# A change to a kernel

A Trainium2 kernel in Tile. Each change is traced through the code before it is run; then its result is given, and at the end why.

## The inputs

The reference program's inputs, by name, type and shape:

~~~text
x: float32 [625, 512]
src: int32 [20625]
dst: int32 [20625]
edge_type_2: int32 [20625]
L0_gnn_basis1: float32 [30, 512, 512]
L0_gnn_att1: float32 [2, 30]
L0_gnn_gate_w1: float32 [2, 512, 1]
L0_gnn_root1: float32 [512, 512]
L0_gnn_bias1: float32 [512]
L0_gnn_basis2: float32 [30, 512, 512]
L0_gnn_att2: float32 [2, 30]
L0_gnn_gate_w2: float32 [2, 512, 1]
L0_gnn_root2: float32 [512, 512]
L0_gnn_bias2: float32 [512]
L0_mix_W_qkv: float32 [512, 1536]
L0_mix_W_out: float32 [512, 512]
L0_mix_b_out: float32 [512]
L0_ffn_Wr: float32 [512, 8]
L0_ffn_br: float32 [8]
L0_ffn_W1: float32 [8, 512, 512]
L0_ffn_b1: float32 [8, 512]
L0_ffn_W2: float32 [8, 512, 512]
L0_ffn_b2: float32 [8, 512]
L1_gnn_W1: float32 [512, 128]
L1_gnn_b1: float32 [128]
L1_gnn_a1s: float32 [128]
L1_gnn_a1d: float32 [128]
L1_gnn_Wsk1: float32 [512, 128]
L1_gnn_bsk1: float32 [128]
L1_gnn_g1: float32 [128]
L1_gnn_be1: float32 [128]
L1_gnn_Wh1: float32 [16, 128, 512]
L1_gnn_bh1: float32 [16, 512]
L1_gnn_Wh2: float32 [16, 512, 128]
L1_gnn_bh2: float32 [16, 128]
L1_gnn_Wsk2: float32 [128, 1024]
L1_gnn_bsk2: float32 [1024]
L1_gnn_W2: float32 [128, 1024]
L1_gnn_b2: float32 [1024]
L1_gnn_a2s: float32 [1024]
L1_gnn_a2d: float32 [1024]
L1_gnn_g2: float32 [1024]
L1_gnn_be2: float32 [1024]
L1_gnn_Wsk3: float32 [1024, 512]
L1_gnn_bsk3: float32 [512]
L1_gnn_W3: float32 [1024, 512]
L1_gnn_b3: float32 [512]
L1_gnn_a3s: float32 [512]
L1_gnn_a3d: float32 [512]
L1_gnn_g3: float32 [512]
L1_gnn_be3: float32 [512]
L1_mix_Wq: float32 [512, 512]
L1_mix_Wkv: float32 [1024, 512]
L1_ffn_Wg: float32 [512, 8]
L1_ffn_W1: float32 [8, 512, 128]
L1_ffn_b1: float32 [8, 128]
L1_ffn_W2: float32 [8, 128, 512]
L1_ffn_b2: float32 [8, 512]
~~~

## The kernel

This version passes the check below. Parts that the changes do not touch are left out, as marked.

~~~python
from contextlib import ExitStack
import concourse.bass as bass
import concourse.tile as tile
from concourse import mybir
from concourse.masks import make_identity, make_upper_triangular
from concourse._compat import with_exitstack
F32 = mybir.dt.float32
F16 = mybir.dt.float16
BF = mybir.dt.bfloat16
I32 = mybir.dt.int32
AF = mybir.ActivationFunctionType
OP = mybir.AluOpType
AX = mybir.AxisListType
PSUM = bass.MemoryType.PSUM
N = 625
P = 125
NT = 5
D = 512
KD = 4
NE = 165
ODG = 11
NW = 626
PACK = 4096
GROUP = 28
NB = 30
# ... lines 26 to 31 stand in the diff
def cols(t):
    return slice(t * P, (t + 1) * P)
def ks(k):
    return slice(k * 128, (k + 1) * 128)
@with_exitstack
def kernel_body(ctx: ExitStack, tc: tile.TileContext, A, out: bass.AP):
    nc = tc.nc
    const = ctx.enter_context(tc.tile_pool(name="const", bufs=1))
    w8 = ctx.enter_context(tc.tile_pool(name="w8", bufs=4, side="right"))
    small = ctx.enter_context(tc.tile_pool(name="small", bufs=3))
    x = const.tile([P, NT, D], F32, name="x")
    xv = const.tile([P, NT, 4 * 129], F32, name="xn")
    xn = xv[:, :, :D]
    xnT = const.tile([128, KD, N], F32, name="xnT")
    cnt0 = const.tile([P, NT, N], F32, name="cnt0")
    cnt1 = const.tile([P, NT, N], F32, name="cnt1")
    ident = const.tile([128, 128], F32, name="ident")
    make_identity(nc, ident)
    eps5 = const.tile([128, 1], F32, name="eps5")
# ... lines 51 to 57 stand in the diff
        turn[0] += 1
        if scalar_only[0] or turn[0] % 2:
            nc.scalar.copy(dst, src)
        else:
            nc.vector.tensor_copy(dst, src)
    def load_w(src, name="w"):
        k = src.shape[0] // 128
        t = w8.tile([128, k, src.shape[1]], F32, tag="w", name=name)
        nc.sync.dma_start(t, src.rearrange("(k p) m -> p k m", p=128))
        return t
    def load_small(pool, src, name):
        t = pool.tile(list(src.shape), F32, name=name)
        nc.sync.dma_start(t, src)
        return t
    def load_row(pool, src, name, p=P):
        t = pool.tile([p, src.shape[0]], F32, name=name)
        nc.sync.dma_start(t, src.partition_broadcast(p))
        return t
    def load_row_sum(pool, a, b, name):
        t = load_row(pool, a, name)
        u = load_row(pool, b, name + "_b")
        nc.gpsimd.tensor_add(t, t, u)
        return t
    def layernorm(src, width, dst, g=None, be=None, leaky=False, tiles=range(NT)):
        for t in tiles:
            n = (width + BANK - 1) // BANK
            w = width // n
            st = small.tile([P, n, 6], F32, name="ln_st")
            for i in range(n):
                nc.vector.bn_stats(st[:, i, :], src(t)[:, i * w:(i + 1) * w])
            mv = small.tile([P, 2], F32, name="ln_mv")
            nc.vector.bn_aggr(mv, st)
            sd = small.tile([P, 1], F32, name="ln_sd")
            nc.scalar.activation(sd, mv[:, 1:2], AF.Sqrt, bias=eps5[:P])
            rs = small.tile([P, 1], F32, name="ln_rs")
            nc.vector.reciprocal(rs, sd)
            d = dst(t)
            if g is None:
                nc.vector.tensor_scalar(d, src(t), mv[:, 0:1], rs, op0=OP.subtract, op1=OP.mult)
            else:
                nc.vector.scalar_tensor_tensor(d, src(t), mv[:, 0:1], g, op0=OP.subtract, op1=OP.mult)
                nc.vector.scalar_tensor_tensor(d, d, rs, be, op0=OP.mult, op1=OP.add)
            if leaky:
                nc.vector.scalar_tensor_tensor(d, d, 0.2, d, op0=OP.mult, op1=OP.max)
    def transpose_rows(psum, src, dst, t, k0=0):
        n = src.shape[1] // 128
        pt = psum.tile([128, n, 128], F32, name="ps1")
        for k in range(n):
            nc.tensor.transpose(pt[:, k, :P], src[:, ks(k)], ident[:P, :P])
        evac(dst[:, k0:k0 + n, cols(t)], pt[:, :, :P])
    def mm_nodes(ps, pairs):
        m = pairs[0][0].shape[1]
        for lo, hi in ((0, BANK), (BANK, N)):
            for i, (l, r) in enumerate(pairs):
                nc.tensor.matmul(ps[:m, lo:hi], l, r[:, lo:hi], start=(i == 0),
                                 stop=(i == len(pairs) - 1))
    def mm(ps, pairs):
        for i, (l, r) in enumerate(pairs):
            nc.tensor.matmul(ps, l, r, start=(i == 0), stop=(i == len(pairs) - 1))
    def feature_map(ps, dst, pool, p, **kw):
        n = dst.shape[-1]
# ... lines 119 to 121 left out
        nc.vector.scalar_tensor_tensor(dst, ps, 0.0, e[:p, :n], op0=OP.max, op1=OP.add)
    esrc = ctx.enter_context(ExitStack())
    wpool = esrc.enter_context(tc.tile_pool(name="wmix", bufs=1))
    keep = esrc.enter_context(tc.tile_pool(name="keepA", bufs=2))
    featA = esrc.enter_context(tc.tile_pool(name="featA", bufs=1))
    basis_pool = esrc.enter_context(tc.tile_pool(name="basis", bufs=3))
    stage_pool = esrc.enter_context(tc.tile_pool(name="stage", bufs=2))
    rowsA = esrc.enter_context(tc.tile_pool(name="rowsA", bufs=1))
    adj = ExitStack()
    epool = adj.enter_context(tc.tile_pool(name="edges", bufs=1))
    ohp = adj.enter_context(tc.tile_pool(name="onehot", bufs=9))
    dec = adj.enter_context(tc.tile_pool(name="decode", bufs=1))
    aps = adj.enter_context(tc.tile_pool(name="adj_ps", bufs=1, space=PSUM))
    early2 = adj.enter_context(tc.tile_pool(name="ps2a", bufs=1, space=PSUM))
    early1 = adj.enter_context(tc.tile_pool(name="ps1a", bufs=2, space=PSUM))
    mps = adj.enter_context(tc.tile_pool(name="mix_ps", bufs=2, space=PSUM))
    banks = [early2, early1, lambda: mps.tile([128, D], F32, name="mix")]
    def two_banks():
        return banks[0].tile([128, 2 * BANK], F32, name="ps2")
    def one_bank():
        return banks[1].tile([128, BANK], F32, name="ps1")
    def mix_bank():
        return banks[2]()
    edges_i = epool.tile([P, 3, NE], I32, name="edges_i")
    for i, n in enumerate(("dst", "src", "edge_type_2")):
        for p in (slice(0, 112), slice(112, P)):
            nc.sync.dma_start(edges_i[p, (1, 0, 2)[i], :], A[n].rearrange("(p c) -> p c", p=P)[p])
    for p in (slice(0, 112), slice(112, P)):
# ... lines 150 to 161 left out
    nc.gpsimd.iota(iota_i, pattern=[[1, NW]], base=0, channel_multiplier=0)
    iota = epool.tile([P, NW], F16, name="iota")
# ... lines 164 to 193 left out
    def decode_fields(main, tail):
# ... lines 195 to 197 left out
        mx = dec.tile([P, 2], F32, name="vmax")
# ... lines 199 to 203 left out
        for k in range(10):
            part = dec.tile([P, NW], I32, name="part", bufs=3)
            nc.vector.tensor_scalar(part, vi, 2 * k, 3, op0=OP.arith_shift_right, op1=OP.bitwise_and)
            nc.scalar.activation((cnt1 if k % 2 else cnt0)[:, k // 2, :], part[:, :N], AF.Copy,
                                 accum_out=sums[:, k:k + 1])
# ... lines 209 to 212 left out
    def not_counts(tot):
        ps = one_bank()
        nc.tensor.matmul(ps[:1, :1], ones, tot, start=True, stop=True)
        flag = const.tile([1, 1], I32, name="flag")
        nc.vector.tensor_scalar(flag, ps[:1, :1], float(P * NE), None, op0=OP.not_equal)
        return flag
    def count_any():
        for t in range(NT):
# ... lines 221 to 223 left out
            while c0 < NE:
# ... lines 225 to 227 left out
                for c in range(c0, c1):
                    od = ohp.tile([P, 128], BF, name="od", bufs=1)
                    nc.vector.tensor_scalar(od, iota[:, :128], dt_[:, c:c + 1], None, op0=OP.is_equal)
                    os_ = ohp.tile([P, NW], BF, name="os")
                    nc.vector.tensor_scalar(os_, iota, edges[:, 0, c:c + 1], edges[:, 2, c:c + 1],
                                            op0=OP.is_equal, op1=OP.mult)
                    nc.tensor.matmul(main, od, os_[:, :BANK], start=c == c0, stop=c == c1 - 1)
                    nc.tensor.matmul(tail, od, os_[:, BANK:], start=c == c0, stop=c == c1 - 1)
                vi = dec.tile([P, NW], I32, name="vi")
                nc.scalar.copy(vi[:, :BANK], main[:P])
                nc.scalar.copy(vi[:, BANK:], tail[:P])
                for dst, op, arg in ((cnt1, OP.arith_shift_right, 12), (cnt0, OP.bitwise_and, PACK - 1)):
                    part = dec.tile([P, NW], I32, name="part", bufs=3)
                    nc.vector.tensor_single_scalar(part, vi, arg, op)
                    if c0 == 0:
                        nc.vector.tensor_copy(dst[:, t, :], part[:, :N])
                    else:
                        nc.vector.tensor_add(dst[:, t, :], dst[:, t, :], part[:, :N])
                c0 = c1
    def mix_bases_1(wpool):
        w = wpool.tile([128, 2, KD * D], F32, name="wmix")
        src = A["L0_gnn_basis1"].rearrange("b (i c) o -> i b c o", c=BROWS)
        acc = [None]
        def step(q):
# ... lines 252 to 254 left out
            bt = basis_pool.tile([128, KD, D], F32, name="basis")
            for j in range(4):
                nc.sync.dma_start(bt[:k, j, :], src[i0 + j, b0:b0 + n])
# ... lines 258 to 262 left out
            if g == 1:
                sg = stage_pool.tile([128, D], F32, name="stage")
                nc.scalar.copy(sg, acc[0])
                for j in range(4):
                    k, p0 = (i0 + j) // 16, 8 * ((i0 + j) % 16)
                    nc.gpsimd.dma_start(w[p0:p0 + 8, :, k * D:(k + 1) * D], sg[32 * j:32 * j + 16, :])
        return w, [lambda q=q: step(q) for q in range(32)]
    def mix_bases_2(wpool):
        w = wpool.tile([128, 2, KD * D], F32, name="wmix")
        for b in range(NB):
            bt = basis_pool.tile([128, KD, D], F32, name="basis")
            nc.sync.dma_start(bt, A["L0_gnn_basis2"][b].rearrange("(k p) o -> p k o", p=128))
            bf = bt.rearrange("p k o -> p (k o)")
            for r in range(2):
# ... lines 277 to 279 left out
                else:
                    nc.vector.scalar_tensor_tensor(w[:, r, :], bf, c, w[:, r, :], op0=OP.mult, op1=OP.add)
        return w
    def nodes_tile(pool, name):
        return pool.tile([P, NT, D], F32, tag="a", name=name)
# ... lines 285 to 288 left out
    def key_value_sums(kvb, kphi, v, p):
        ps = one_bank()
        mm(ps[:, :129], [(kphi[:, t, ks(p)], v[:, t, 129 * p:129 * p + 129]) for t in range(NT)])
        for j in range(2):
            h = slice(64 * j, 64 * j + 64)
            nc.vector.tensor_copy(kvb[h, p, h], ps[h, h])
            nc.vector.tensor_copy(kvb[h, p, 128 + j:129 + j], ps[h, 128:129])
    def mixed_values(r, z, qT, kvb, t, times=None):
        ps = two_banks()
        for p in range(4):
            c = BANK * (p // 2) + 130 * (p % 2)
            mm(ps[:P, c:c + 130], [(qT[:, p, cols(t)], kvb[:, p, :])])
# ... lines 301 to 305 left out
            nc.vector.tensor_scalar_mul(z, z, times)
        for b in range(2):
            nc.vector.tensor_mul(r[:, 256 * b:256 * b + 256].rearrange("p (i j e) -> p i j e", i=2, j=2),
                                 o[:, b, :, :128].rearrange("p i (j e) -> p i j e", e=64),
                                 z4[:, b, :, :, None].to_broadcast([P, 2, 2, 64]))
# ... lines 311 to 317 stand in the diff
        mm(ps[:P], [(xnT[:, k, cols(t)], wk[:, k, :]) for k in range(KD)])
        feature_map(ps[:P], kphi[:, t, :D], dec, P, tag="part", bufs=3)
    def value(t):
        ps = one_bank()
        mm(ps[:P], [(xnT[:, k, cols(t)], wv[:, k, :]) for k in range(KD)])
# ... lines 323 to 325 left out
    def query(m):
        ps = two_banks()
        mm_nodes(ps, [(wq[:, k, ks(m)], xnT[:, k, :]) for k in range(KD)])
# ... lines 329 to 336 left out
    for n in BGROUPS:
        k = BROWS * n
        pick = rowsA.tile([NB, 128], F32, name="att_pick")
        nc.vector.tensor_copy(pick[:, :k].rearrange("p (b c) -> p b c", b=n),
                              ident[:NB, b0:b0 + n, None].to_broadcast([NB, n, BROWS]))
        ps = one_bank()
        nc.tensor.matmul(ps[:k, :2], pick[:, :k], attT, start=True, stop=True)
        mask = rowsA.tile([128, BROWS], F32, name="att_mask", bufs=2)
        nc.vector.tensor_reduce(mask[:k], ident[:k, :k].rearrange("p (b c) -> p c b", b=n), AX.X, OP.add)
# ... lines 346 to 349 left out
        att1.append(a)
        b0 += n
    gwp = []
    for i in range(2):
# ... lines 354 to 356 left out
        gwp.append(g)
    strips = rowsA.tile([128, 2], F32, name="strips")
    nc.vector.tensor_reduce(strips, ident.rearrange("p (k c) -> p c k", k=4)[:, 0:2, :], AX.X, OP.add)
    wm1, steps = mix_bases_1(wpool)
    def mix(n=1):
        for step in steps[:n]:
            step()
# ... lines 364 to 368 left out
    layernorm(lambda t: x[:, t, :], D, lambda t: xn[:, t, :])
    count_group(2)
    for t in range(NT):
        transpose_rows(early1, xn[:, t, :], xnT, t)
    for g in range(2, NE // ODG):
# ... lines 374 to 382 left out
        for _ in range(0 if g == 2 else 2 if g in (5, 8) else 1):
# ... lines 384 to 386 left out
    for p in range(4):
        key_value_sums(kvb, kphi, v, p)
        mix(p % 2)
    flag = not_counts(tot)
    in_order.__exit__(None, None, None)
    again = nc.values_load(flag, min_val=0, max_val=1)
    with tc.If(again > 0):
        count_any()
    adj.close()
# ... lines 396 to 401 stand in the diff
    in_order = tc.manual_schedule(engines={mybir.EngineType.PE})
    in_order.__enter__()
    bias1 = load_row(tmpA, A["L0_gnn_bias1"], "bias1")
    root2 = load_w(A["L0_gnn_root2"], "root2")
    wout = load_w(A["L0_mix_W_out"], "wout")
    def gate_sums(psg, layer, t):
        ps = one_bank()
        for k in range(KD):
            nc.tensor.matmul(ps[32 * k:32 * k + 32, :P], gwp[layer - 1][:, k, :], xnT[:, k, cols(t)],
# ... lines 411 to 413 left out
        return lambda: mm(psg[:P, 2 * t:2 * t + 2], [(g, strips)])
# ... lines 415 to 418 left out
    def aggregated(layer, gate, between=lambda: None):
        yT = []
        for r, cnt in ((0, cnt0), (1, cnt1)):
            gx = nodes_tile(act, f"gx{layer}_{r}")
            for t in range(NT):
                nc.scalar.activation(gx[:, t, :], xn[:, t, :], AF.Copy, scale=gate[:, t, r:r + 1])
            y = keep.tile([128, KD, N], F32, tag="a", name=f"yT{layer}_{r}")
            for m in range(KD):
                ps = two_banks()
                mm_nodes(ps, [(gx[:, t, ks(m)], cnt[:, t, :]) for t in range(NT)])
                evac(y[:, m, :], ps[:, :N])
                between()
            yT.append(y)
        return yT
    def dense(ps, pairs, first, last):
        for i, (l, r) in enumerate(pairs):
            nc.tensor.matmul(ps[:P], l, r, start=first and i == 0, stop=last and i == len(pairs) - 1)
    def relation_pairs(yT, wm, t):
        return [(yT[r][:, k, cols(t)], wm[:, r, k * D:(k + 1) * D]) for r in range(2) for k in range(KD)]
    psg = one_bank()
    waiting = None
    for t in range(NT):
        late = gate_sums(psg, 1, t)
        if waiting:
            waiting()
        waiting = late
# ... lines 445 to 449 left out
    for t in range(NT):
        r = attn[:, t, :]
        z = small.tile([P, 8], F32, name="z")
        mixed_values(r, z, qT, kvb, t)
        if waiting:
            waiting()
        waiting = lambda r=r, t=t: transpose_rows(ps1, r, qT, t)
# ... lines 457 to 461 left out
    for n in ("L0_gnn_bias2", "L0_mix_b_out"):
        row = stage_pool.tile([128, D], F32, name="stage")
# ... lines 464 to 467 left out
    psg = one_bank()
    sums = []
    for t in range(NT):
        ps = one_bank()
        dense(ps, [(xnT[:, k, cols(t)], root[:, k, :]) for k in range(KD)], True, False)
        if t:
            transpose_rows(ps1, xn[:, t - 1, :], xnT, t - 1)
        dense(ps, relation_pairs(yT1, wm1, t), False, True)
        with tc.high_priority(offset=400):
            nc.vector.tensor_add(xn[:, t, :], ps[:P], bias1)
            nc.scalar.activation(xn[:, t, :], xn[:, t, :], AF.Relu)
        if sums:
            sums.pop()()
        if t:
            sums.append(gate_sums(psg, 2, t - 1))
    def own_pairs(t):
        return ([(xnT[:, k, cols(t)], root2[:, k, :]) for k in range(KD)]
                + [(attnT[:, k, cols(t)], wout[:, k, :]) for k in range(KD)])
    begun = {0: one_bank()}
    dense(begun[0], own_pairs(0), True, False)
    transpose_rows(ps1, xn[:, 4, :], xnT, 4)
    begun[1] = one_bank()
# ... lines 490 to 492 left out
    gate = gates_of(psg)
    yT2 = aggregated(2, gate)
    xd = tc.dram_tile([(8 + EXTRA) * 128, D], F32, name="xd")
    yd = tc.dram_tile([(8 + EXTRA) * 128, D], F32, name="yd")
    zero = stage_pool.tile([128, D], F32, name="stage")
# ... lines 498 to 522 stand in the diff
        nc.sync.dma_start(t, w[e].rearrange("(k p) m -> p k m", p=128))
        return t
    def load_expert(i, e):
        pool = w8 if i % 6 < 2 else wexp
# ... lines 527 to 534 stand in the diff
            dense(ps, own_pairs(t), True, False)
        if t > 1:
            routed(t - 2)
        dense(ps, relation_pairs(yT2, wm2, t), False, True)
        with tc.high_priority(offset=400):
            nc.vector.tensor_add(x[:, t, :], x[:, t, :], ps[:P])
            layernorm(lambda t: x[:, t, :], D, lambda t: xn[:, t, :], tiles=[t])
# ... lines 542 to 549 stand in the diff
    def norm_and_transpose():
        layernorm(lambda t: x[:, t, :], D, lambda t: xn[:, t, :])
        for t in range(NT):
            transpose_rows(ps1, xn[:, t, :], xnT, t)
    def softmax8(pool, ps, bias=None):
        lg = pool.tile([P, NT, 8], F32, name="lg")
        if bias is None:
            nc.vector.tensor_copy(lg, ps)
        else:
            nc.vector.tensor_add(lg, ps, bias)
        mx = pool.tile([P, NT], F32, name="mx")
        nc.vector.tensor_reduce(mx, lg, AX.X, OP.max)
        nc.vector.tensor_sub(lg, lg, mx[:, :, None].to_broadcast([P, NT, 8]))
        nc.scalar.activation(lg, lg, AF.Exp)
        sm = pool.tile([P, NT], F32, name="sm")
        nc.vector.tensor_reduce(sm, lg, AX.X, OP.add)
        nc.vector.reciprocal(sm, sm)
        nc.vector.tensor_mul(lg, lg, sm[:, :, None].to_broadcast([P, NT, 8]))
        return lg
    def router(pool, wr, bias=None):
        ps = one_bank()
        for t in range(NT):
            mm(ps[:P, 8 * t:8 * t + 8], [(xnT[:, k, cols(t)], wr[:, 8 * k:8 * k + 8]) for k in range(KD)])
        return softmax8(pool, ps[:P, :8 * NT].rearrange("p (t e) -> p t e", e=8), bias)
    for t in range(NT):
        nc.gpsimd.tensor_add(cnt0[:, t, :], cnt0[:, t, :], cnt1[:, t, :])
# ... lines 576 to 606 stand in the diff
        nc.vector.tensor_scalar(xe, n_e, 128.0, None, op0=OP.is_gt)
        for k in range(2, EXTRA + 1):
            nc.vector.scalar_tensor_tensor(xe, n_e, 128.0 * k, xe, op0=OP.is_gt, op1=OP.add)
        ends = [rows.tile([P, 8], F32, name=f"ends{i}") for i in range(3)]
        cur = xe
        for i, sh in enumerate((1, 2, 4)):
            nc.vector.tensor_copy(ends[i][:, :sh], cur[:, :sh])
            nc.vector.tensor_add(ends[i][:, sh:], cur[:, sh:], cur[:, :8 - sh])
# ... lines 615 to 621 stand in the diff
        pr = rows.tile([P, NT, 8], F32, name="pr")
        nc.vector.tensor_mul(pr, oh, first[:, None, :].to_broadcast([P, NT, 8]))
        nc.vector.tensor_reduce(lo, pr, AX.X, OP.add)
# ... lines 625 to 634 stand in the diff
                                    blocks[:1, :, None].to_broadcast([1, EXTRA, 8]), OP.is_le)
            eid = rows.tile([1, EXTRA], F32, name="eid")
            nc.vector.tensor_reduce(eid, done, AX.X, OP.add)
            eid_i = rows.tile([1, EXTRA], I32, name="eid_i")
            nc.vector.tensor_scalar(eid_i, eid, 7.0, None, op0=OP.min)
            more = rows.tile([1, 1], I32, name="more")
            nc.vector.tensor_scalar(more, cur[:1, 7:8], float(SURE), None, op0=OP.is_gt)
            nc.vector.tensor_sub(lg, lg, mx[:, :, None].to_broadcast([P, NT, 8]))
            nc.scalar.activation(lg, lg, AF.Exp)
            top = rows.tile([P, NT], F32, name="top")
            nc.vector.tensor_reduce(top, lg, AX.X, OP.add)
            nc.vector.reciprocal(top, top)
            return eid_i, more, top
        scatters = []
        for t in range(NT):
            sc = nc.gpsimd.indirect_dma_start(
                out=xd, out_offset=bass.IndirectOffsetOnAxis(ap=slot[:, t:t + 1], axis=0),
                in_=xn[:, t, :], in_offset=None)
            for other in scatters:
                tc.declare_no_dep(sc.ins, other.ins, reason="no slot is used twice")
# ... lines 655 to 667 stand in the diff
                bias = b1[:, 4 * i:4 * i + 4]
                nc.sync.dma_start(brow, A["L0_ffn_b2"][i].partition_broadcast(128))
            else:
                e = nc.values_load(eid_i[:, i - 8:i - 7], engines=(mybir.EngineType.SP,), min_val=0, max_val=7)
                w1, w2 = load_expert(i, e)
                bias = hp.tile([128, 4], F32, name="b1x")
                nc.sync.dma_start(bias, A["L0_ffn_b1"].rearrange("p (e m) -> p e m", m=4)[:, e, :])
# ... lines 675 to 682 stand in the diff
            for m in range(KD):
                mm(ps[:, m, :], [(w1[:, k, ks(m)], xgT[:, k, :]) for k in range(KD)])
            for m in range(KD):
                if m % 2:
                    nc.scalar.activation(hT[:, m, :], ps[:, m, :], AF.Relu, bias=bias[:, m:m + 1])
                else:
                    nc.vector.tensor_scalar(hT[:, m, :], ps[:, m, :], bias[:, m:m + 1], 0.0, op0=OP.add, op1=OP.max)
            def rest():
                ps = two_banks()
# ... lines 692 to 714 stand in the diff
        rows = st.enter_context(tc.tile_pool(name="rowsC", bufs=1))
        gp = st.enter_context(tc.tile_pool(name="gatC", bufs=2))
# ... lines 717 to 726 stand in the diff
                nc.tensor.transpose(ps[:P, t, :P], s[:, t, 0:1].to_broadcast([P, P]), ident[:P, :P])
            sb = gp.tile([P, NT, P], F32, name="s_src", bufs=1)
            nc.scalar.copy(sb, ps[:P, :NT, :P])
            return sb.rearrange("p t q -> p (t q)")
        class Attention:
            def __init__(self, s):
# ... lines 733 to 740 left out
            def tile(self, t):
                sd = self.s[:, t, 1:2]
                w = gp.tile([P, N], F32, name="gat_w")
                m = small.tile([P, 3], F32, name="gat_m")
                nc.vector.tensor_tensor_reduce(out=w, in0=neg[:, t, :], in1=self.sb, op0=OP.add, op1=OP.max,
                                               scale=1.0, scalar=-3.0e38, accum_out=m[:, 0:1])
                e = gp.tile([P, N], F32, name="gat_e")
                nc.scalar.activation(e, w, AF.Identity, bias=sd, scale=1.0)
                leaky(e)
                nc.vector.tensor_scalar(m[:, 1:2], m[:, 0:1], sd, -1.0, op0=OP.add, op1=OP.mult)
                nc.vector.scalar_tensor_tensor(m[:, 2:3], m[:, 1:2], 0.2, m[:, 1:2], op0=OP.mult, op1=OP.min)
                nc.scalar.activation(e, e, AF.Exp, bias=m[:, 2:3])
                nc.vector.tensor_tensor_reduce(out=w, in0=e, in1=cnt[:, t, :], op0=OP.mult, op1=OP.add,
                                               scale=1.0, scalar=0.0, accum_out=self.den[:, t:t + 1])
                pt = two_banks().rearrange("p (t q) -> p t q", q=128)
                fill()
                for j in range(NT):
                    nc.tensor.transpose(pt[:P, j, :P], w[:, cols(j)], ident[:P, :P])
                evac(self.cT[:, :, cols(t)], pt[:P, :NT, :P])
        fillers = []
        def fill(n=1):
            for f in fillers[:n]:
                f()
# ... lines 764 to 770 stand in the diff
            mm(ps[:P], [(xnT[:, k, cols(t)], w_["k"][:, k, :]) for k in range(KD)])
            feature_map(ps[:P], kphi[:, t, :], mt, P)
        def value(t):
            ps = one_bank()
            mm(ps[:P], [(xnT[:, k, cols(t)], w_["v"][:, k, :]) for k in range(KD)])
            v = xv[:, t, :].rearrange("p (a b) -> p a b", b=129)
            nc.scalar.mul(v[:, :, :128], ps[:P].rearrange("p (a b) -> p a b", b=128), 1.0 / N)
            nc.gpsimd.memset(v[:, :, 128:129], 1.0)
        def query(m):
            ps = two_banks()
            mm_nodes(ps, [(w_["q"][:, k, ks(m)], xnT[:, k, :]) for k in range(KD)])
            feature_map(ps[:, :N], qT[:, m, :], mt, 128)
        def kv(p):
            key_value_sums(kvb, kphi, xv, p)
        def mixed(t):
            z = mt.tile([P, 8], F32, name="z")
# ... lines 787 to 807 stand in the diff
        in_order.__enter__()
        with ExitStack() as s1:
            lp = s1.enter_context(tc.tile_pool(name="gat1", bufs=1))
            hp = s1.enter_context(tc.tile_pool(name="heads", bufs=2))
# ... lines 812 to 820 stand in the diff
                nc.vector.tensor_copy(sc1[:, t, :], ps[:P, 256:258])
                nc.scalar.copy(h1[:, t, :], ps[:P, :128])
                nc.vector.tensor_add(sk1[:, t, :], ps[:P, 128:256], bb1)
            key(0)
            fillers += [lambda: (key(1), key(2)), lambda: key(3), lambda: key(4), lambda: value(0), lambda: value(1)]
            att = Attention(sc1)
            value(2)
            for t in range(NT):
                ps = one_bank()
                mm(ps[:P, :128], [(att.cT[:, j, cols(t)], h1[:, j, :]) for j in range(NT)])
                nc.vector.scalar_tensor_tensor(y1[:, t, :], ps[:P, :128], att.rd[:, t:t + 1], sk1[:, t, :],
                                               op0=OP.mult, op1=OP.add)
            layernorm(lambda t: y1[:, t, :], 128, lambda t: y1[:, t, :], g1, be1)
# ... lines 834 to 837 left out
            for t in range(NT):
                transpose_rows(ps1, y1[:, t, :], y1T[:, None, :], t)
            acc = lp.tile([128, N], F32, name="acc")
            def first_half(h):
                hm = feats_tile(hp, "hm")
                for m in range(KD):
                    ps = two_banks()
                    mm_nodes(ps, [(wh[h // 4][0][:, h % 4, ks(m)], y1T)])
                    b = bh1[:, 4 * h + m:4 * h + m + 1]
                    if m % 2:
                        nc.scalar.activation(hm[:, m, :], ps[:, :N], AF.Relu, bias=b)
                    else:
                        nc.vector.tensor_scalar(hm[:, m, :], ps[:, :N], b, 0.0, op0=OP.add, op1=OP.max)
                return hm
            def second_half(h, hm):
                sg = acc if h == 0 else hp.tile([128, N], F32, name="sg")
                for lo, hi in ((0, BANK), (BANK, N)):
                    ps = one_bank()[:, :hi - lo]
                    mm(ps, [(wh[h // 4][1][:, 4 * (h % 4) + m, :], hm[:, m, lo:hi]) for m in range(KD)])
                    nc.scalar.activation(sg[:, lo:hi], ps, AF.Sigmoid, bias=bh2[:, h:h + 1])
# ... lines 858 to 861 left out
            for h in range(16):
                if h % 4 == 0:
                    wh1 = w8.tile([128, 4, 512], F32, tag="w", name="wh1")
                    nc.sync.dma_start(wh1, A["L1_gnn_Wh1"][h:h + 4].rearrange("h p k -> p h k"))
                    wh2 = w8.tile([128, 16, 128], F32, tag="w", name="wh2")
                    nc.sync.dma_start(wh2, A["L1_gnn_Wh2"].rearrange("h (k p) d -> p (h k) d", p=128)
                                      [:, 4 * h:4 * h + 16, :])
                    wh.append((wh1, wh2))
# ... lines 870 to 875 left out
            nc.vector.scalar_tensor_tensor(y1T, acc, 1.0 / 16.0, y1T, op0=OP.mult, op1=OP.mult)
        with ExitStack() as s2:
            lp = s2.enter_context(tc.tile_pool(name="gat2", bufs=1))
            wl2 = w8.tile([128, 2, 1024], F32, tag="w", name="wl2")
            for i, n in enumerate(("L1_gnn_W2", "L1_gnn_Wsk2")):
                nc.sync.dma_start(wl2[:, i, :], A[n])
            wa2 = rows.tile([128, 2], F32, name="wa2")
            for i, n in enumerate(("L1_gnn_a2s", "L1_gnn_a2d")):
                a2 = gp.tile([128, 1024], F32, name="a_row", bufs=1)
                nc.sync.dma_start(a2, A[n].partition_broadcast(128))
                weight_dot(wa2[:, i:i + 1], wl2[:, 0, :], a2)
# ... lines 887 to 890 left out
            with tc.tile_pool(name="rows2", bufs=1) as rp:
                y2 = rp.tile([P, NT, 1024], F32, name="y2")
                bb2 = load_row(rp, A["L1_gnn_b2"], "bb2")
                bsk2 = gp.tile([128, 1024], F32, name="a_row", bufs=1)
                nc.sync.dma_start(bsk2[:P], A["L1_gnn_bsk2"].partition_broadcast(P))
                nc.gpsimd.tensor_add(bb2, bb2, bsk2[:P])
                ps = one_bank()
                nc.tensor.transpose(ps[:, :16], gb, ident[:16, :16])
# ... lines 899 to 902 left out
                ps = one_bank()
                for t in range(NT):
                    mm(ps[:P, 2 * t:2 * t + 2], [(y1T[:, cols(t)], wa2)])
                nc.vector.tensor_copy(sc2.rearrange("p t i -> p (t i)"), ps[:P, :2 * NT])
                def skip(t):
                    for c in range(2):
                        ps = one_bank()
                        mm(ps[:P], [(y1T[:, cols(t)], wl2[:, 1, c * BANK:(c + 1) * BANK])])
                        o = y2[:, t, c * BANK:(c + 1) * BANK]
                        nc.vector.tensor_add(o, ps[:P], bb2[:, c * BANK:(c + 1) * BANK])
                def nodes_again():
                    for lo, hi in ((0, 3), (3, NT)):
                        ps = one_bank().rearrange("p (t q) -> p t q", q=128)
                        for t in range(lo, hi):
                            nc.tensor.transpose(ps[:P, t - lo, :], y1T[:, cols(t)], ident)
# ... lines 918 to 946 left out
                def columns(t):
                    for c in range(2):
                        pt = one_bank().rearrange("p (k q) -> p k q", q=128)
# ... lines 950 to 990 left out
            logits = one_bank()
# ... lines 992 to 1007 left out
    with ExitStack() as st:
        rows = st.enter_context(tc.tile_pool(name="rowsE", bufs=1))
        hp = st.enter_context(tc.tile_pool(name="hD", bufs=2))
        b1 = load_small(rows, A["L1_ffn_b1"], "fb1")
# ... lines 1012 to 1048 left out
        ps = one_bank()
# ... lines 1050 to 1052 left out
        first = hidden(0)
# ... lines 1054 to 1115 left out
~~~

## The check

Each version is built for the chip and then run in the instruction-level simulator with its race detector on. The run must end, and the outputs must be finite and agree with the reference within bounds. A version can fail by a data race, a semaphore race, a deadlock, NaN or inf, wrong values, a read of memory that it has not written, or a refusal by the build. The simulator fills memory that was never written with NaN and refuses most reads of bytes that still belong to an earlier tile. Tile gives a tile its slot at its first write; tiles of one tag take their slots in the order in which the code first writes them, while other ready work may be reordered; a deadlock over slots is found when the kernel is built. The race detector takes semaphore waits and drains, with what follows from them, as order. Queue order serves between TensorE's matmuls and transposes, except in the row-tile case below; on another engine it does not order a compute instruction's write after an earlier compute instruction's read, whatever the distance. It also counts as data races, when nothing orders them, two engines on one PSUM bank and 32-partition quadrant, reads included; two matmuls from different row tiles of one tiling mode into one bank and quadrant; and two Pool instructions in which different Q7 cores both read or both write the same 16 partitions, the cores being counted from each operand's start partition. A wait on an engine's compute instruction covers its earlier compute instructions. Most reads of SBUF or PSUM bytes last written under another tensor's name are refused, padding included.

## Change 1, to the kernel above

~~~diff
--- before.py
+++ after.py
@@ -26,6 +26,7 @@
 BGROUPS = (15, 15)
 BROWS = 8
 EXTRA = 4
+NEAR = 2
 SURE = 2
 BANK = 512
 NEG_BIG = -1.0e30
@@ -51,7 +52,6 @@
     nc.gpsimd.memset(eps5, 1e-5)
     ones = const.tile([P, 1], F32, name="ones")
     nc.gpsimd.memset(ones, 1.0)
-    route = ctx.enter_context(tc.tile_pool(name="route", bufs=1))
     turn = [0]
     scalar_only = [True]
     def evac(dst, src):
@@ -311,7 +311,7 @@
     kphi = keep.tile([P, NT, 516], F32, tag="a", name="kphi")
     v = keep.tile([P, NT, 516], F32, tag="a", name="v")
     qT = featA.tile([128, KD, N], F32, name="qT")
-    kvb = featA.tile([128, 4, 130], F32, name="kvb")
+    kvb = const.tile([128, 4, 130], F32, name="kvb")
     nc.gpsimd.memset(kvb, 0.0)
     def key(t):
         ps = one_bank()
@@ -396,6 +396,7 @@
     ps2 = ctx.enter_context(tc.tile_pool(name="ps2", bufs=2, space=PSUM))
     ps1 = ctx.enter_context(tc.tile_pool(name="ps1", bufs=4, space=PSUM))
     banks[:] = [ps2, ps1, one_bank]
+    lpool = ctx.enter_context(tc.tile_pool(name="late", bufs=1, side="right"))
     wpool2 = esrc.enter_context(tc.tile_pool(name="wmix2", bufs=1))
     act = esrc.enter_context(tc.tile_pool(name="actR", bufs=2))
     tmpA = esrc.enter_context(tc.tile_pool(name="tmpR", bufs=1))
@@ -498,25 +499,36 @@
     nc.gpsimd.memset(zero, 0.0)
     for i in range(8 + EXTRA):
         nc.gpsimd.dma_start(xd[128 * i:128 * i + 128, :], zero)
-    for i in range(8 + SURE, 8 + EXTRA):
+    for i in range(7 + SURE, 8 + EXTRA):
         nc.gpsimd.dma_start(yd[128 * i:128 * i + 128, :], zero)
     def iota_row(width, step, base, name):
-        ti = route.tile([P, width], I32, name=name + "_i")
+        ti = lpool.tile([P, width], I32, name=name + "_i")
         nc.gpsimd.iota(ti, pattern=[[step, width]], base=base, channel_multiplier=0)
-        tf = route.tile([P, width], F32, name=name)
+        tf = lpool.tile([P, width], F32, name=name)
         nc.vector.tensor_copy(tf, ti)
         return tf
     down = iota_row(8, -1, 8, "down")
-    first = iota_row(8, 128, 0, "first")
+    first = iota_row(8, 128, -1, "first")
+    up = iota_row(128, 1, 1, "up")
+    row_i = lpool.tile([128, 1], I32, name="row_i")
+    nc.gpsimd.iota(row_i, pattern=[[0, 1]], base=128 * (7 + SURE), channel_multiplier=1)
+    last_row = lpool.tile([128, 1], F32, name="last_row")
+    nc.vector.tensor_copy(last_row, row_i)
     blocks = iota_row(EXTRA, 1, 0, "blocks")
-    before = route.tile([P, P], F32, name="before")
-    make_upper_triangular(nc, before, val=1.0, diag=False)
-    allp = route.tile([P, P], F32, name="allp")
+    before = lpool.tile([P, P], F32, name="before")
+    make_upper_triangular(nc, before, val=1.0, diag=True)
+    allp = lpool.tile([P, P], F32, name="allp")
     nc.gpsimd.memset(allp, 1.0)
-    wr = load_small(route, A["L0_ffn_Wr"], "wr")
-    b1 = load_small(route, A["L0_ffn_b1"], "b1")
-    br = load_row(route, A["L0_ffn_br"], "br")
-    past = route.tile([P, NT + 1, 8], F32, name="past")
+    wr = load_small(lpool, A["L0_ffn_Wr"], "wr")
+    b1 = load_small(lpool, A["L0_ffn_b1"], "b1")
+    br = load_row(lpool, A["L0_ffn_br"], "br")
+    a1 = [load_row(lpool, A[n], n[-3:], 128) for n in ("L1_gnn_a1s", "L1_gnn_a1d")]
+    bb1 = load_row_sum(lpool, A["L1_gnn_b1"], A["L1_gnn_bsk1"], "bb1")
+    g1 = load_row(lpool, A["L1_gnn_g1"], "g1")
+    be1 = load_row(lpool, A["L1_gnn_be1"], "be1")
+    bh1 = load_small(lpool, A["L1_gnn_bh1"], "bh1")
+    bh2 = load_small(lpool, A["L1_gnn_bh2"], "bh2")
+    past = lpool.tile([P, NT + 1, 8], F32, name="past")
     nc.gpsimd.memset(past[:, 0, :], 0.0)
     def expert(w, e, name, pool):
         t = pool.tile([128, KD, D], F32, tag="w", name=name)
@@ -527,8 +539,25 @@
         return expert(A["L0_ffn_W1"], e, "w1e", pool), expert(A["L0_ffn_W2"], e, "w2e", pool)
     weights = [load_expert(0, 0)]
     logits = [one_bank()]
+    lg = lpool.tile([P, NT, 8], F32, name="lg")
+    mx = lpool.tile([P, NT], F32, name="mx")
+    oh = lpool.tile([P, NT, 8], F32, name="oh")
+    pick = lpool.tile([P, NT], F32, name="pick")
     def routed(t):
-        mm(logits[0][:P, 8 * t:8 * t + 8], [(xnT[:, k, cols(t)], wr[:, 8 * k:8 * k + 8]) for k in range(KD)])
+        if t == NT - 1:
+            logits.append(one_bank())
+        mm(logits[-1][:P, 8 * t:8 * t + 8], [(xnT[:, k, cols(t)], wr[:, 8 * k:8 * k + 8]) for k in range(KD)])
+    def chosen(ps, lo, hi):
+        n, ts = hi - lo, slice(lo, hi)
+        nc.vector.tensor_add(lg[:, ts, :], ps[:P, 8 * lo:8 * hi].rearrange("p (t e) -> p t e", e=8),
+                             br[:, None, :].to_broadcast([P, n, 8]))
+        nc.vector.tensor_reduce(mx[:, ts], lg[:, ts, :], AX.X, OP.max)
+        nc.vector.tensor_tensor(oh[:, ts, :], lg[:, ts, :], mx[:, ts, None].to_broadcast([P, n, 8]), OP.is_equal)
+        nc.vector.tensor_mul(oh[:, ts, :], oh[:, ts, :], down[:, None, :].to_broadcast([P, n, 8]))
+        nc.vector.tensor_reduce(pick[:, ts], oh[:, ts, :], AX.X, OP.max)
+        nc.vector.tensor_tensor(oh[:, ts, :], oh[:, ts, :], pick[:, ts, None].to_broadcast([P, n, 8]), OP.is_equal)
+        for t in range(lo, hi):
+            nc.vector.tensor_add(past[:, t + 1, :], past[:, t, :], oh[:, t, :])
     for t in range(NT):
         ps = begun[t] if t in begun else one_bank()
         if t not in begun:
@@ -542,8 +571,10 @@
         if t:
             transpose_rows(ps1, xn[:, t - 1, :], xnT, t - 1)
     routed(NT - 2)
+    chosen(logits[0], 0, NT - 1)
     transpose_rows(ps1, xn[:, NT - 1, :], xnT, NT - 1)
     routed(NT - 1)
+    chosen(logits[1], NT - 1, NT)
     in_order.__exit__(None, None, None)
     esrc.close()
     scalar_only[0] = False
@@ -576,31 +607,30 @@
         nc.gpsimd.tensor_add(cnt0[:, t, cols(t)], cnt0[:, t, cols(t)], ident[:P, :P])
         nc.vector.tensor_scalar(cnt1[:, t, :], cnt0[:, t, :], 0.0, NEG_BIG, op0=OP.is_equal, op1=OP.mult)
     cnt, neg = cnt0, cnt1
+    def weight_dot(dst, w, a):
+        junk = lpool.tile([128, 1024], BF, name="junk")
+        nc.vector.scalar_tensor_tensor(junk[:w.shape[0], :w.shape[1]], w, 1.0, a, op0=OP.mult, op1=OP.mult,
+                                       accum_out=dst)
     with ExitStack() as st:
         rows = st.enter_context(tc.tile_pool(name="rowsB", bufs=1))
         wexp = st.enter_context(tc.tile_pool(name="wexp", bufs=8))
         hp = st.enter_context(tc.tile_pool(name="hB", bufs=3))
         weights += [load_expert(i, i) for i in (1, 2)]
-        lg = rows.tile([P, NT, 8], F32, name="lg")
-        nc.vector.tensor_add(lg, logits[0][:P, :8 * NT].rearrange("p (t e) -> p t e", e=8),
-                             br[:, None, :].to_broadcast([P, NT, 8]))
-        mx = rows.tile([P, NT], F32, name="mx")
-        nc.vector.tensor_reduce(mx, lg, AX.X, OP.max)
-        oh = rows.tile([P, NT, 8], F32, name="oh")
-        nc.vector.tensor_tensor(oh, lg, mx[:, :, None].to_broadcast([P, NT, 8]), OP.is_equal)
-        nc.vector.tensor_mul(oh, oh, down[:, None, :].to_broadcast([P, NT, 8]))
-        pick = rows.tile([P, NT], F32, name="pick")
-        nc.vector.tensor_reduce(pick, oh, AX.X, OP.max)
-        nc.vector.tensor_tensor(oh, oh, pick[:, :, None].to_broadcast([P, NT, 8]), OP.is_equal)
-        for t in range(NT):
-            nc.vector.tensor_add(past[:, t + 1, :], past[:, t, :], oh[:, t, :])
         ps = one_bank()
-        mm(ps[:P, 40:48], [(allp, past[:, NT, :])])
         mm(ps[:P, 0:40], [(before, oh.rearrange("p t e -> p (t e)")),
                           (allp, past[:, :NT, :].rearrange("p t e -> p (t e)"))])
-        n_e = ps[:P, 40:48]
+        pse = one_bank()
+        mm(pse[:P, :8], [(allp, past[:, NT, :])])
+        n_e = pse[:P, :8]
         rk = rows.tile([P, NT, 8], F32, name="rk")
         nc.vector.tensor_mul(rk, oh, ps[:P, 0:40].rearrange("p (t e) -> p t e", e=8))
+        near = []
+        def one_hot(e):
+            sel = hp.tile([P, NT, 128], F32, name="sel", bufs=NEAR)
+            nc.vector.tensor_tensor(sel, up[:, None, :].to_broadcast([P, NT, 128]),
+                                    rk[:, :, e:e + 1].to_broadcast([P, NT, 128]), OP.is_equal)
+            near.append(sel)
+        one_hot(0)
         rank = rows.tile([P, NT], F32, name="rank")
         nc.vector.tensor_reduce(rank, rk, AX.X, OP.add)
         xe = rows.tile([P, 8], F32, name="xe")
@@ -615,7 +645,7 @@
             cur = ends[i]
         start = rows.tile([P, 8], F32, name="start")
         nc.vector.tensor_sub(start, cur, xe)
-        nc.vector.tensor_scalar(start, start, 128.0, 896.0, op0=OP.mult, op1=OP.add)
+        nc.vector.tensor_scalar(start, start, 128.0, 895.0, op0=OP.mult, op1=OP.add)
         nc.vector.tensor_sub(start, start, first)
         lo = rows.tile([P, NT], F32, name="lo")
         hi = rows.tile([P, NT], F32, name="hi")
@@ -625,10 +655,12 @@
         pr2 = rows.tile([P, NT, 8], F32, name="pr2")
         nc.vector.tensor_mul(pr2, oh, start[:, None, :].to_broadcast([P, NT, 8]))
         nc.vector.tensor_reduce(hi, pr2, AX.X, OP.add)
-        nc.vector.scalar_tensor_tensor(hi, rank, 128.0, hi, op0=OP.is_ge, op1=OP.mult)
+        nc.vector.scalar_tensor_tensor(hi, rank, 128.0, hi, op0=OP.is_gt, op1=OP.mult)
         nc.vector.tensor_add(lo, lo, rank)
         slot = rows.tile([P, NT], I32, name="slot")
         nc.vector.tensor_add(slot, lo, hi)
+        for e in range(1, NEAR):
+            one_hot(e)
         def choices():
             done = rows.tile([1, EXTRA, 8], F32, name="done")
             nc.vector.tensor_tensor(done, cur[:1, None, :].to_broadcast([1, EXTRA, 8]),
@@ -655,13 +687,12 @@
             scatters.append(sc)
         eid_i, more, top = choices()
         def gathered(i):
-            t = hp.tile([128, D], F32, name="xg", bufs=8 + SURE)
+            t = hp.tile([128, D], F32, name="xg", bufs=8 + SURE - NEAR)
             nc.sync.dma_start(t, xd[128 * i:128 * i + 128, :])
             return t
-        xg = [gathered(i) for i in range(8 + SURE)]
+        xg = [None] * NEAR + [gathered(i) for i in range(NEAR, 8 + SURE)]
         weights += [load_expert(i, i) for i in (3, 4, 5)]
         def block(i):
-            src = xg[i] if i < 8 + SURE else gathered(i)
             brow = hp.tile([128, D], F32, name="b2row", bufs=2)
             if i < 8:
                 w1, w2 = weights[i] if i < 6 else load_expert(i, i)
@@ -675,8 +706,13 @@
                 nc.sync.dma_start(brow, A["L0_ffn_b2"][e].partition_broadcast(128))
             xgT = hp.tile([128, KD, 128], F32, name="xgT")
             pt = one_bank().rearrange("p (k q) -> p k q", q=128)
-            for k in range(KD):
-                nc.tensor.transpose(pt[:, k, :], src[:, ks(k)], ident)
+            if i < NEAR:
+                for k in range(KD):
+                    mm(pt[:, k, :], [(xn[:, t, ks(k)], near[i][:, t, :]) for t in range(NT)])
+            else:
+                src = xg[i] if i < 8 + SURE else gathered(i)
+                for k in range(KD):
+                    nc.tensor.transpose(pt[:, k, :], src[:, ks(k)], ident)
             nc.scalar.copy(xgT, pt)
             hT = hp.tile([128, KD, 128], F32, name="hTe")
             ps = one_bank().rearrange("p (k q) -> p k q", q=128)
@@ -692,23 +728,55 @@
                 mm(ps[:, :D], [(hT[:, k, :], w2[:, k, :]) for k in range(KD)])
                 ye = hp.tile([128, D], F32, name="ye")
                 nc.vector.tensor_add(ye, ps[:, :D], brow)
-                (nc.sync if i == 7 + SURE else nc.gpsimd).dma_start(yd[128 * i:128 * i + 128, :], ye)
+                if i == 7 + SURE:
+                    return ye
+                (nc.sync if i > 7 + SURE else nc.gpsimd).dma_start(yd[128 * i:128 * i + 128, :], ye)
             return rest
+        wl1 = []
+        def scores():
+            w = w8.tile([128, KD, 258], F32, tag="w", name="wl1")
+            for i, n in enumerate(("L1_gnn_W1", "L1_gnn_Wsk1")):
+                nc.sync.dma_start(w[:, :, 128 * i:128 * i + 128], A[n].rearrange("(k p) m -> p k m", p=128))
+            for k in range(KD):
+                for i in range(2):
+                    weight_dot(w[:, k, 256 + i:257 + i], w[:, k, :128], a1[i])
+            wl1.append(w)
+        def last_rows():
+            sf = rows.tile([P, NT], F32, name="sf")
+            nc.vector.tensor_add(sf, lo, hi)
+            ps = two_banks().rearrange("p (t q) -> p t q", q=128)
+            for t in range(NT):
+                nc.tensor.transpose(ps[:, t, :P], sf[:, t:t + 1].to_broadcast([P, 128]), ident[:P, :P])
+            sel = rows.tile([128, NT, P], F32, name="sel_last")
+            nc.vector.tensor_scalar(sel, ps[:, :NT, :P], last_row, None, op0=OP.is_equal)
+            return sel
         rest = block(0)
         for i in range(1, 8 + SURE):
+            if i == 4:
+                sel_last = last_rows()
+            if i == 7 + SURE:
+                scores()
             after = block(i)
             rest()
             rest = after
-        rest()
         full = nc.values_load(more, min_val=0, max_val=1)
         with tc.If(full > 0):
             for i in range(8 + SURE, 8 + EXTRA):
                 block(i)()
+        yg = [hp.tile([P, D], F32, name="yg", bufs=NT) for _ in range(NT)]
         for t in range(NT):
-            yg = hp.tile([P, D], F32, name="yg", bufs=NT)
-            nc.gpsimd.indirect_dma_start(out=yg, out_offset=None, in_=yd,
+            nc.gpsimd.indirect_dma_start(out=yg[t], out_offset=None, in_=yd,
                                          in_offset=bass.IndirectOffsetOnAxis(ap=slot[:, t:t + 1], axis=0))
-            nc.vector.scalar_tensor_tensor(x[:, t, :], yg, top[:, t:t + 1], x[:, t, :], op0=OP.mult, op1=OP.add)
+        ye = rest()
+        for t in range(NT):
+            ps = one_bank()
+            mm(ps[:P], [(sel_last[:, t, :], ye)])
+            nc.vector.scalar_tensor_tensor(x[:, t, :], ps[:P], top[:, t:t + 1], x[:, t, :], op0=OP.mult, op1=OP.add)
+        for t in range(NT):
+            nc.vector.scalar_tensor_tensor(x[:, t, :], yg[t], top[:, t:t + 1], x[:, t, :], op0=OP.mult, op1=OP.add)
+            layernorm(lambda t: x[:, t, :], D, lambda t: xn[:, t, :], tiles=[t])
+            transpose_rows(ps1, xn[:, t, :], xnT, t)
+        wl1 = wl1[0]
     def leaky(v):
         nc.vector.scalar_tensor_tensor(v, v, 0.2, v, op0=OP.mult, op1=OP.max)
     with ExitStack() as st:
@@ -717,10 +785,6 @@
         g1p = st.enter_context(tc.tile_pool(name="gat1C", bufs=1))
         mp = st.enter_context(tc.tile_pool(name="mixC", bufs=1))
         mt = st.enter_context(tc.tile_pool(name="mixCt", bufs=2))
-        def weight_dot(dst, w, a):
-            junk = gp.tile([128, 1024], BF, name="junk", bufs=1)
-            nc.vector.scalar_tensor_tensor(junk[:w.shape[0], :w.shape[1]], w, 1.0, a, op0=OP.mult, op1=OP.mult,
-                                           accum_out=dst)
         def source_row(s):
             ps = two_banks().rearrange("p (t q) -> p t q", q=128)
             for t in range(NT):
@@ -764,7 +828,6 @@
             del fillers[:n]
         kphi = nodes_tile(mp, "kphi1")
         qT = mp.tile([128, KD, N], F32, name="qT1")
-        kvb = mp.tile([128, 4, 130], F32, name="kvb1")
         w_ = {}
         def key(t):
             ps = one_bank()
@@ -787,21 +850,8 @@
             r = mt.tile([128, N], F32, name="fm")[:P, :D]
             mixed_values(r, z, qT, kvb, t, float(N))
             nc.vector.tensor_add(x[:, t, :], x[:, t, :], r)
-        wl1 = w8.tile([128, KD, 258], F32, tag="w", name="wl1")
-        for i, n in enumerate(("L1_gnn_W1", "L1_gnn_Wsk1")):
-            nc.sync.dma_start(wl1[:, :, 128 * i:128 * i + 128], A[n].rearrange("(k p) m -> p k m", p=128))
-        a1 = [load_row(rows, A[n], n[-3:], 128) for n in ("L1_gnn_a1s", "L1_gnn_a1d")]
         w_["k"] = load_w(A["L1_mix_WkvT"][:, 0:512], "wk1")
         w_["v"] = load_w(A["L1_mix_WkvT"][:, 512:1024], "wv1")
-        for k in range(KD):
-            for i in range(2):
-                weight_dot(wl1[:, k, 256 + i:257 + i], wl1[:, k, :128], a1[i])
-        bb1 = load_row_sum(rows, A["L1_gnn_b1"], A["L1_gnn_bsk1"], "bb1")
-        g1 = load_row(rows, A["L1_gnn_g1"], "g1")
-        be1 = load_row(rows, A["L1_gnn_be1"], "be1")
-        bh1 = load_small(rows, A["L1_gnn_bh1"], "bh1")
-        bh2 = load_small(rows, A["L1_gnn_bh2"], "bh2")
-        nc.gpsimd.memset(kvb, 0.0)
         y1 = g1p.tile([P, NT, 128], F32, name="y1")
         y1T = g1p.tile([128, N], F32, name="y1T")
         in_order = tc.manual_schedule(engines={mybir.EngineType.PE})
@@ -812,9 +862,6 @@
             h1 = lp.tile([P, NT, 128], F32, name="h1")
             sk1 = lp.tile([P, NT, 128], F32, name="sk1")
             sc1 = lp.tile([P, NT, 2], F32, name="sc1")
-            for t in range(NT):
-                layernorm(lambda t: x[:, t, :], D, lambda t: xn[:, t, :], tiles=[t])
-                transpose_rows(ps1, xn[:, t, :], xnT, t)
             for t in range(NT):
                 ps = one_bank()
                 mm(ps[:P, :258], [(xnT[:, k, cols(t)], wl1[:, k, :]) for k in range(KD)])
~~~

### Trace

1. Hunks in order.
- `NEAR = 2` is added, and the left pool `route` goes.
- `kvb` moves from `featA` to `const`, and the second `kvb1` and its memset go.
- `lpool` opens on the right after `adj.close()`.
- Zeroing of `yd` starts at block 9.
- `first` gets base -1; `up`, `row_i`, `last_row` and the layer 1 rows (`a1`, `bb1`, `g1`, `be1`, `bh1`, `bh2`) go into `lpool`.
- `lg`, `mx`, `oh`, `pick` move to `lpool`; `chosen` runs on two logits banks.
- `weight_dot` puts `junk` in `lpool`.
- `pse` is split off `ps`; `one_hot` makes `sel`; ranks become 1-based.
- `xg` has 8 slots instead of 10; blocks 0 and 1 gather by matmul.
- Block 9 returns `ye`, `last_rows` builds `sel_last`, and `scores` loads `wl1` early.
- The tail combines `yg` and `ye`, then normalizes and transposes.

2. Are the slot numbers kept? `before` with `diag=True` gives rank r+1. `first` = 128e-1, so `lo` = 128e+r. `start` = 128s+895-(128e-1) = 128s+896-128e, so for r >= 128 the sum is 896+128s+r, the old value. `OP.is_gt` 128 on r+1 equals the old `is_ge` on r. The numbers agree.

3. Is `near` right? `up` is 1..128 and `rk` is zero for another expert, so only rows of expert e with rank 1..128 match. `mm(pt[:, k, :], [(xn[:, t, ks(k)], near[i][:, t, :])...])` contracts 125 partitions into [128, 128], the transposed gather. Each group closes before the next starts in that bank, so a later clear of the written bits cannot harm a finished sum.

4. Logits: `routed` writes columns 0..31 in the first bank and 32..39 in the second; `chosen(logits[0], 0, NT - 1)` reads 0..31 and `chosen(logits[1], NT - 1, NT)` reads 32..39. `past[:, 0, :]` is set by memset before. Every column read has been written.

5. Is the shared `kvb` clean in layer 1? `key_value_sums` rewrites the same diagonal blocks and columns 128+j; the off-diagonal zeros from the first memset are never overwritten in the printed lines. That serves both layers.

6. Block 9: `yd` blocks 9..11 are zeroed, blocks 0..8 are stored, and the gather reads zeros for block 9. `sel_last` compares the slot with 1152+partition, so `mm(ps[:P], [(sel_last[:, t, :], ye)])` adds exactly those rows. `ye` has 128 written rows; empty slots come from zeroed `xd`, hence finite values. The transposes in `last_rows` fill 640 of 1024 columns across two banks, each 128-column piece inside one bank.

7. Does the pending `rest` of block 9 starve the If? Its `hTe` and `b2row` stay live. In the If, `block(i)()` finishes block 10 before block 11, so with slots taken from a free list `b2row` needs one free slot of two, and `hTe` one of three. Expert weights 9, 10 and 11 go to `wexp` (9%6=3, 4, 5), which has 8 slots. No circular wait shows.

8. New operands: VectorE takes one PSUM tensor in `scalar_tensor_tensor(x, ps, top, x)`; the second is SBUF. `last_row` is a [128, 1] scalar. The GpSimd additions touch SBUF only. All legal. `wl1` is written by DMA and `weight_dot` before the tail's readers.

9. Space, per partition, in the expert phase, padding to 32 bytes.
- `const`: x 10240, xv 10336, xnT 10016, cnt 25024, ident 512, small ones 96, kvb 2080 = 58304.
- `w8`: 4 x 8192 = 32768. `small`: about 800.
- `lpool`: iotas 1280 (`up` pair 1024, others 256), `before` and `allp` 1024, `wr` and `b1` 256, `br`, `mx`, `pick` 96, `a1` 1024, `bb1` pair 1024, `g1` and `be1` 1024, `bh1` 256, `bh2` 64, `past` 192, `lg` and `oh` 320, `junk` 2048 = 8608. The widths of `wr`, `b1`, `bh1` and `bh2` follow from their indexing.
- `wexp`: 8 x 8192 = 65536.
- `hB`: `sel` 5120, `xg` 8 x 2048 = 16384, `b2row` 4096, `xgT`, `hTe`, `ye` 18432, `yg` 10240, `b1x` 96 = 54368.
- `rowsB`: `sel_last` 2528 and about 1100 of small rows.
The sum is about 224000 bytes.

10. Is that within the limit? The Trainium skill's SBUF page gives 224 KiB active and about 208 KiB usable after the descriptor scratch. The same sum for the version before is 56224 + 32768 + 800 + 1696 (`route`) + 65536 + 53344 + about 1400 = about 211800, which fits. The change saves 4096 in `xg` and adds 5120 (`sel`), 2528 (`sel_last`), 2080 (`kvb`) and about 6900 (`lpool` over `route`). The new total is over by about 11000.

11. The earlier phase, with `lpool` open beside `esrc`: 58304 + 32768 + 800 + `wmix` 16384 + `keepA` 20672 + qT 10016 + `basis` 24576 + `stage` 4096 + `wmix2` 16384 + `actR` 20480 + `bias1` 2048 = 206528, before `rowsA`'s rows. With 8608 it is about 215100, also above the usable space; even without `junk` it is about 213000 before the unseen rows. Before the change the two `kvb` places cancel and 1696 stands instead of 8608: about 208200, which fits.

12. Weighing: arithmetic, orders and slots of the new routing close. The printed pools in two phases exceed the usable partition, and such an excess is met at the build, ahead of any run. The reserve is the one uncertain number: a build with a smaller scratch area would admit 224000 bytes. The forecast is a refusal for space.

Verdict before the run: the build refuses it (chance of passing: 36 in 100).

### Result

The version was refused by the build.

~~~text
ValueError: Not enough space for pool "actR" with 20 kb per partition, max_allocated=0 in MemoryType.SB. There was 17.3125 kb per partition left
  Pool allocated at kernel.py:401
  line 1160, in kernel: kernel_body(tc, aps, out)
~~~

## Trying a fix

Step 11 of the trace already found this fault: 17.3125 kb remain where "actR" wants 20, 2752 bytes short, and "tmpR" with `bias1` follows. `lpool`, opened beside `esrc`, holds 6912 bytes more than `route`. Steps 9 and 10 give the same slip in the expert phase.

~~~diff
--- before.py
+++ after.py
@@ -502,20 +502,13 @@
     for i in range(7 + SURE, 8 + EXTRA):
         nc.gpsimd.dma_start(yd[128 * i:128 * i + 128, :], zero)
-    def iota_row(width, step, base, name):
-        ti = lpool.tile([P, width], I32, name=name + "_i")
+    def iota_row(width, step, base, name, pool=lpool):
+        ti = pool.tile([P, width], I32, name=name + "_i")
         nc.gpsimd.iota(ti, pattern=[[step, width]], base=base, channel_multiplier=0)
-        tf = lpool.tile([P, width], F32, name=name)
+        tf = pool.tile([P, width], F32, name=name)
         nc.vector.tensor_copy(tf, ti)
         return tf
     down = iota_row(8, -1, 8, "down")
     first = iota_row(8, 128, -1, "first")
-    up = iota_row(128, 1, 1, "up")
-    row_i = lpool.tile([128, 1], I32, name="row_i")
-    nc.gpsimd.iota(row_i, pattern=[[0, 1]], base=128 * (7 + SURE), channel_multiplier=1)
-    last_row = lpool.tile([128, 1], F32, name="last_row")
-    nc.vector.tensor_copy(last_row, row_i)
     blocks = iota_row(EXTRA, 1, 0, "blocks")
-    before = lpool.tile([P, P], F32, name="before")
-    make_upper_triangular(nc, before, val=1.0, diag=True)
     allp = lpool.tile([P, P], F32, name="allp")
     nc.gpsimd.memset(allp, 1.0)
@@ -523,10 +516,4 @@
     b1 = load_small(lpool, A["L0_ffn_b1"], "b1")
     br = load_row(lpool, A["L0_ffn_br"], "br")
-    a1 = [load_row(lpool, A[n], n[-3:], 128) for n in ("L1_gnn_a1s", "L1_gnn_a1d")]
-    bb1 = load_row_sum(lpool, A["L1_gnn_b1"], A["L1_gnn_bsk1"], "bb1")
-    g1 = load_row(lpool, A["L1_gnn_g1"], "g1")
-    be1 = load_row(lpool, A["L1_gnn_be1"], "be1")
-    bh1 = load_small(lpool, A["L1_gnn_bh1"], "bh1")
-    bh2 = load_small(lpool, A["L1_gnn_bh2"], "bh2")
     past = lpool.tile([P, NT + 1, 8], F32, name="past")
     nc.gpsimd.memset(past[:, 0, :], 0.0)
@@ -578,4 +565,12 @@
     in_order.__exit__(None, None, None)
     esrc.close()
+    late = ExitStack()
+    lrow = late.enter_context(tc.tile_pool(name="late1", bufs=1))
+    a1 = [load_row(lrow, A[n], n[-3:], 128) for n in ("L1_gnn_a1s", "L1_gnn_a1d")]
+    bb1 = load_row_sum(lrow, A["L1_gnn_b1"], A["L1_gnn_bsk1"], "bb1")
+    g1 = load_row(lrow, A["L1_gnn_g1"], "g1")
+    be1 = load_row(lrow, A["L1_gnn_be1"], "be1")
+    bh1 = load_small(lrow, A["L1_gnn_bh1"], "bh1")
+    bh2 = load_small(lrow, A["L1_gnn_bh2"], "bh2")
     scalar_only[0] = False
     def norm_and_transpose():
@@ -609,5 +604,5 @@
     cnt, neg = cnt0, cnt1
     def weight_dot(dst, w, a):
-        junk = lpool.tile([128, 1024], BF, name="junk")
+        junk = rows.tile([128, 1024], BF, name="junk")
         nc.vector.scalar_tensor_tensor(junk[:w.shape[0], :w.shape[1]], w, 1.0, a, op0=OP.mult, op1=OP.mult,
                                        accum_out=dst)
@@ -617,4 +612,11 @@
         hp = st.enter_context(tc.tile_pool(name="hB", bufs=3))
         weights += [load_expert(i, i) for i in (1, 2)]
+        up = iota_row(128, 1, 1, "up", rows)
+        row_i = rows.tile([128, 1], I32, name="row_i")
+        nc.gpsimd.iota(row_i, pattern=[[0, 1]], base=128 * (7 + SURE), channel_multiplier=1)
+        last_row = rows.tile([128, 1], F32, name="last_row")
+        nc.vector.tensor_copy(last_row, row_i)
+        before = rows.tile([P, P], F32, name="before")
+        make_upper_triangular(nc, before, val=1.0, diag=True)
         ps = one_bank()
         mm(ps[:P, 0:40], [(before, oh.rearrange("p t e -> p (t e)")),
@@ -748,5 +750,5 @@
             for t in range(NT):
                 nc.tensor.transpose(ps[:, t, :P], sf[:, t:t + 1].to_broadcast([P, 128]), ident[:P, :P])
-            sel = rows.tile([128, NT, P], F32, name="sel_last")
+            sel = hp.tile([128, NT, P], F32, tag="sel", name="sel_last", bufs=NEAR)
             nc.vector.tensor_scalar(sel, ps[:, :NT, :P], last_row, None, op0=OP.is_equal)
             return sel
@@ -764,5 +766,5 @@
             for i in range(8 + SURE, 8 + EXTRA):
                 block(i)()
-        yg = [hp.tile([P, D], F32, name="yg", bufs=NT) for _ in range(NT)]
+        yg = [hp.tile([P, D], F32, tag="xg", name="yg", bufs=8 + SURE - NEAR) for _ in range(NT)]
         for t in range(NT):
             nc.gpsimd.indirect_dma_start(out=yg[t], out_offset=None, in_=yd,
@@ -781,4 +783,5 @@
         nc.vector.scalar_tensor_tensor(v, v, 0.2, v, op0=OP.mult, op1=OP.max)
     with ExitStack() as st:
+        st.enter_context(late)
         rows = st.enter_context(tc.tile_pool(name="rowsC", bufs=1))
         gp = st.enter_context(tc.tile_pool(name="gatC", bufs=2))
~~~

`lpool` falls to 1568 bytes, under `route`'s 1696. The expert phase gains about 12192 bytes by the change and now loses 10240 (`yg` in the `xg` slots) and 2528 (`sel_last` in a `sel` slot), so it ends below the passing version. Both reuses follow the old tiles' last reads. Layer 1 stays neutral; its last phase keeps `kvb`, with its room unseen. A fault hidden behind the refusal, in slots or races, is the main risk. Chance of passing: 66 in 100.

The patched version deadlocked.

~~~text
DeadlockException: Deadlock detected!
Tile wh2_9075 (needed by I-9076, InstDMACopy from kernel.py::917) is waiting for a slot of tag 'w' of pool 'w8' (bufs=4); all of that tag's slots are held by wh1_9073, wk1_8733, wl1_8388, wv1_8735.
Tile b2row_8477 (needed by I-8476, BassTileConditionalBlock from kernel.py::765) is waiting for a slot of tag 'b2row' (without tag= or offset=, a tile's tag is its name) of pool 'hB' (bufs=2); only 1 of that tag's slots is held (by b2row_8407), but this control-flow block can't start until as many are free as its body uses.
If the tiles on a line above must be live at the same time, raise bufs= for their tag or give some of them another tag.
  line 1162, in kernel: with _tile.TileContext(nc) as tc:
~~~

### A second try, on top of the first

The refusal for space is gone, and a slot deadlock that it hid now shows. Tag `b2row` of pool `hB` has bufs=2. The change runs block 9's `rest()` only after the If, and that call adds `brow`, so one slot (b2row_8407) is still held. The If's body makes blocks 10 and 11, each with a `b2row`, and the block cannot start until two slots are free. `rest()` comes after the block and first writes a `ye`, a tag that the body writes first, so neither moves. Step 7 of the trace counted one free slot as enough. The line on 'w' follows from this: `wl1` waits for its reader, which needs `xnT` from behind the If, while `wh2` wants a slot. A repair needs three `b2row` slots, 2048 bytes more, and room for them; `junk` takes 2048 in `rowsB` though `scores` needs 256.

~~~diff
--- before.py
+++ after.py
@@ -604,5 +604,5 @@
     cnt, neg = cnt0, cnt1
     def weight_dot(dst, w, a):
-        junk = rows.tile([128, 1024], BF, name="junk")
+        junk = rows.tile([128, w.shape[1]], BF, name="junk")
         nc.vector.scalar_tensor_tensor(junk[:w.shape[0], :w.shape[1]], w, 1.0, a, op0=OP.mult, op1=OP.mult,
                                        accum_out=dst)
@@ -696,5 +696,5 @@
         weights += [load_expert(i, i) for i in (3, 4, 5)]
         def block(i):
-            brow = hp.tile([128, D], F32, name="b2row", bufs=2)
+            brow = hp.tile([128, D], F32, name="b2row", bufs=3)
             if i < 8:
                 w1, w2 = weights[i] if i < 6 else load_expert(i, i)
~~~

With three slots, block 9 holds one and the If finds two. The pending call also holds one of three `hTe` and one of eight `wexp` slots, against two and four wanted, so those suffice. Space rises by 2048 and falls by 1792 in the expert phase, about 320 bytes below the passing version by this count. Layer 1's `junk` still takes its widest size. Races and values, which no run has yet reached, remain the risk. Chance of passing: 71 in 100.

The patched version passed the check.

The last run confirms that the version now builds, ends and agrees with the reference; it was not run on a chip. The patches cure both faults for the check. They give up part of the early loading: the layer 1 rows load only after `esrc.close()`, and `yg` waits for free `xg` slots. `bufs=3` was tested only together with the narrower `junk`, so the need for that narrowing is not proven. The second try says that a repair needs three `b2row` slots, which is too strong. By the slot counts, calling `rest()` before the If and keeping only its `ye` would free the `b2row` slot as well: `ye` would hold one of three slots and the If wants two.

## Why change 1 failed

A pool is charged for the slots of all its tags while it is open, even for tiles first written much later. The limit of about 208 KiB is the usable space on the Trainium skill's SBUF page. Before the change `route` was small, and the layer 1 rows, `junk` and the routing tiles stood in pools opened after `esrc.close()`.

The second fault has its own rule: while a tile that is read only after a conditional block holds a slot of a tag, as `b2row` shows here, the block starts only when that tag has as many slots free as its body uses for the tiles that it makes, although the body finishes one block of rows before the next. A tile whose last read must come after the block keeps its slot throughout. Before the change `rest()` ran ahead of the If, so no `b2row` was held when it began.

On a chip. The build refuses this version, so no program exists and nothing reaches a chip.

The trace in hindsight. Step 11 decided the first refusal: it summed the phase in which `esrc` and `lpool` are both open. The build stopped earlier in that phase, before `bias1` in `tmpR` was counted; the printed tiles up to and including `actR` already give about 213088. Steps 9 and 10 named a second excess, about 11000 bytes in the expert phase. No run tested it alone; the patched version lacks it and stands about 320 bytes below the version before the change.

Step 7 is false. It took one free `b2row` slot as enough and saw no circular wait, but the If wants two while block 9 holds one, and the first patched version deadlocked there. Step 12 repeats the error where it says that the slots close. This did not alter the verdict, since the build stopped earlier for space.

Two details are false without effect: in step 6 the transposes of `last_rows` write 5 x 125 = 625 columns within a span of 640, and step 12 calls the reserve the one uncertain number although `small` was approximate too. The doubt about the reserve is likely settled: a full 229376 bytes would need about 19040 in left-out tiles.

To carry over. When a change moves later tiles into a pool that opens earlier, add up that pool's whole size, late tiles included, against every pool open with it, and do this for each phase in turn. When it moves a tile's last read behind a conditional block, and that read must come after the block, count that tile's slot as held and ask for as many free ones as the whole body uses for the tiles that it makes.
